# A change to a kernel

A Trainium2 kernel in Tile for eight cores. Each change is traced through the code before it is run; then its result is given, and at the end why.

## The inputs

From the reference program:

~~~python
kernel_name = 'mk_adaln_ffn_d1_seqx_r4_18b7fc'
~~~

The reference program's inputs, by name, type and shape, before any split over the cores:

~~~text
x: bfloat16 [64, 64, 1024]
cond_128: bfloat16 [64, 128]
L0_cond_W0: bfloat16 [128, 128]
L0_cond_b0: bfloat16 [128]
L0_cond_W1: bfloat16 [128, 128]
L0_cond_b1: bfloat16 [128]
L0_cond_W2: bfloat16 [128, 8]
L0_cond_b2: bfloat16 [8]
L0_cond_weight: bfloat16 [8, 64, 64, 1]
L0_cond_bias_k: bfloat16 [8, 64]
L0_ffn_w_gate: bfloat16 [2752, 1024]
L0_ffn_w_up: bfloat16 [2752, 1024]
L0_ffn_w_down: bfloat16 [1024, 2752]
~~~

## The kernel

This version passes the check below.

~~~python
import concourse.bass as bass
import concourse.tile as tile
from concourse import mybir
from concourse.libnrt import PhysicalAddress, get_dma_mask_from_physical, logical_to_physical_core_id
BF = mybir.dt.bfloat16
F32 = mybir.dt.float32
U16 = mybir.dt.uint16
OP = mybir.AluOpType
AF = mybir.ActivationFunctionType
AX = mybir.AxisListType
ET = mybir.EngineType
PS = bass.MemoryType.PSUM
GROUPS = [list(range(8))]
I_DIM = 2752
NEL = I_DIM * 1024
EPS = 1e-5
KB = 1024
def input_shard_spec():
    eight = ("core_a", "core_b", "hbm")
    return {
        "x": (eight, None),
        "cond_128": (eight, None),
        "L0_ffn_w_gate": (eight, None),
        "L0_ffn_w_up": (eight, None),
        "L0_ffn_w_down": (eight, None),
    }
def kernel(tc: tile.TileContext, ins: dict, outs: list) -> None:
    nc = tc.nc
    out = outs[0]
    x, cond = ins["x"], ins["cond_128"]
    w_gate, w_up, w_down = ins["L0_ffn_w_gate"], ins["L0_ffn_w_up"], ins["L0_ffn_w_down"]
    with (
        tc.tile_pool(name="keep", bufs=1) as keep,
        tc.tile_pool(name="big", bufs=1) as big,
        tc.tile_pool(name="psgu", bufs=2, space=PS) as psgu,
        tc.tile_pool(name="pstr", bufs=3, space=PS) as pstr,
        tc.tile_pool(name="pssm", bufs=1, space=PS) as pssm,
        tc.tile_pool(name="dram", bufs=1, space=bass.MemoryType.DRAM) as dram,
        tc.manual_schedule(engines={ET.PE, ET.DVE, ET.Activation, ET.SP, ET.Pool}),
    ):
        inter = keep.tile([128, 22, 512], BF, name="inter")
        x_sb = keep.tile([128, 4, 1024], BF, name="x_sb")
        stD = keep.tile([128, 22, 128], BF, name="stD")
        identb = keep.tile([128, 128], BF, name="identb")
        thr = keep.tile([128, 2], F32, name="thr")
        thrd = keep.tile([128, 2], F32, name="thrd")
        scal = keep.tile([128, 4], F32, name="scal")
        sumg_all = keep.tile([128, 8, 2], F32, name="sumg_all")
        sumd_all = keep.tile([1, 8, 2], F32, name="sumd_all")
        OFF_D = 64 * KB + 22528
        OFF_K = 138 * KB + 512
        hT = big.tile([128, 8, 512], BF, name="hT", offset=OFF_K)
        stA = [big.tile([128, 2, 8, 128], BF, name=f"stA{t}", offset=OFF_K + (8 + 4 * t) * KB) for t in range(2)]
        gts = [big.tile([128, 2, 512], BF, name=f"gt{i}", offset=OFF_K + (16 + 2 * i) * KB) for i in range(3)]
        uqs = [big.tile([128, 2, 512], BF, name=f"uq{i}", offset=OFF_K + (22 + 2 * i) * KB) for i in range(2)]
        stR = big.tile([128, 2, 8, 88], BF, name="stR", offset=OFF_K + 26 * KB)
        Ag = [big.tile([128, 8, 1, 4, 128], BF, name=f"Ag{i}", offset=8 * KB * i) for i in range(2)]
        Au = big.tile([128, 8, 1, 8, 128], BF, name="Au", offset=16 * KB)
        A1 = big.tile([128, 8, 2, 8, 128], BF, name="A1", offset=32 * KB)
        R1 = big.tile([128, 8, 2, 8, 88], BF, name="R1", offset=64 * KB)
        off = OFF_D
        def early(shape, dt, name):
            nonlocal off
            t = big.tile(shape, dt, name=name, offset=off)
            n = 1
            for s in shape[1:]:
                n *= s
            n *= 4 if dt == F32 else 2
            off += (n + 31) // 32 * 32
            return t
        natD = early([128, I_DIM], BF, "natD")
        natDr = early([128, 704], BF, "natDr")
        abd = early([128, I_DIM], BF, "abd")
        ta = early([128, 1024], BF, "ta")
        tb = early([128, 1024], BF, "tb")
        cst = early([128, 2], F32, "cst")
        crow = early([1, 128], F32, "crow")
        accd = early([128, 4], F32, "accd")
        sumd_mine = early([1, 2], F32, "sumd_mine")
        natG = early([128, 2, 1024], BF, "natG")
        natU = early([128, 2, 1024], BF, "natU")
        rstG = early([88, 1024], BF, "rstG")
        rstU = early([88, 1024], BF, "rstU")
        cT = early([128, 8], BF, "cT")
        condn = early([8, 128], BF, "condn")
        W0b = early([128, 128], BF, "W0b")
        W1b = early([128, 128], BF, "W1b")
        W2b = early([128, 8], BF, "W2b")
        bcol = early([128, 2], BF, "bcol")
        b2b = early([1, 8], BF, "b2b")
        wk = early([128, 4, 64], BF, "wk")
        bk = early([8, 64], BF, "bk")
        cg = early([128, 128], F32, "cg")
        identf = early([128, 128], F32, "identf")
        id2 = early([128, 64], BF, "id2")
        id2e = early([128, 64, 8], BF, "id2e")
        oneb = early([128, 1], BF, "oneb")
        ones1 = early([1, 8], F32, "ones1")
        row0 = early([128, 128], BF, "row0")
        aw = early([128, 4, 64], BF, "aw")
        warm = early([128, 512], BF, "warm")
        acc = early([128, 2], F32, "acc")
        ab = [early([128, 1024], BF, f"ab{i}") for i in range(6)]
        gel = early([1, 8], F32, "gel")
        OFF_W = 108 * KB
        Tt = big.tile([128, 4, 4, 256], BF, name="Tt", offset=OFF_W)
        Sb = [big.tile([128, 4, 4, 128], BF, name=f"Sb{i}", offset=OFF_W + 8 * KB + 4 * KB * i) for i in range(3)]
        Fb = [
            [big.tile([128, 256], F32, name=f"F{i}{v}", offset=OFF_W + 20 * KB + 4 * KB * i + KB * v) for v in range(4)]
            for i in range(2)
        ]
        def allgather(cc, k, dst, src, pat):
            inc = cc.remote_dma_broadcast_einops(dst[:], src[:], remote_sem=cc.sems[k], repeat=pat)
            cc.wait_inc(cc.sems[k], inc, acquire=[dst[:]])
        def quant(ap, n, th):
            nc.vector.tensor_scalar(out=ta[:, 0:n], in0=ap, scalar1=-1.0, scalar2=th, op0=OP.mult, op1=OP.is_gt)
            nc.vector.tensor_scalar(out=tb[:, 0:n], in0=ap, scalar1=th, scalar2=None, op0=OP.is_gt)
            nc.vector.tensor_tensor(out=ap, in0=tb[:, 0:n], in1=ta[:, 0:n], op=OP.subtract)
        def transposes(blocks, pt=None, o=0):
            if pt is None:
                pt = pstr.tile([128, 1024], BF, name="tr")
            for ap, kk, wd in blocks:
                nc.tensor.transpose(pt[0:wd, o : o + kk], ap, identb[0:kk, 0:kk])
                o += kk
            return pt
        def own_transposes(nat, t, k0=0, k1=8, pt=None):
            return transposes([(nat[:, t, k * 128 : k * 128 + 128], 128, 128) for k in range(k0, k1)], pt, k0 * 128)
        def rest_transposes(j):
            rst = rstU if j else rstG
            return transposes([(rst[:, k * 128 : k * 128 + 128], 88, 128) for k in range(8)])
        nab = 0
        def absb(src, p, n, dst=None):
            nonlocal nab
            if dst is None:
                dst = ab[nab]
                nab += 1
            nc.vector.tensor_scalar(
                out=dst[0:p, 0:n].bitcast(U16), in0=src.bitcast(U16), scalar1=0x7FFF, scalar2=None, op0=OP.bitwise_and
            )
            return dst
        def colsum(out_ap, src, p, n, first, last):
            cs = [(o, min(128, n - o)) for o in range(0, n, 128)]
            cs.insert(1, cs.pop())
            for i, (o, w) in enumerate(cs):
                nc.tensor.matmul(
                    out_ap[0:w],
                    lhsT=src[0:p, o : o + w],
                    rhs=oneb[0:p, :],
                    start=first and i == 0,
                    stop=last and i == len(cs) - 1,
                )
        with (
            tc.collective(
                replica_groups=GROUPS, shared_outs=[sumg_all[:], Ag[0][:], Ag[1][:], Au[:], A1[:], R1[:], sumd_all[:]], sems=7
            ) as cc,
        ):
            def col(ap):
                return ap.rearrange("(p o) -> p o", o=1)
            nc.vector.memset(warm[:], 0.0)
            nc.vector.memset(ones1[:], 1.0)
            wn = lambda w: w[0:256, :].rearrange("(t p) h -> p t h", p=128)
            nc.sync.dma_start(out=natG[:, 0, :], in_=wn(w_gate)[:, 0, :])
            nc.scalar.dma_start(out=condn[:], in_=cond[:, :])
            nc.sync.dma_start(out=W0b[:], in_=ins["L0_cond_W0"][:, :])
            nc.scalar.dma_start(out=bcol[:, 0:1], in_=col(ins["L0_cond_b0"][:]))
            nc.scalar.dma_start(out=bcol[:, 1:2], in_=col(ins["L0_cond_b1"][:]))
            nc.scalar.activation(out=gel[:], in_=ones1[:], func=AF.Gelu)
            nc.sync.dma_start(out=W1b[:], in_=ins["L0_cond_W1"][:, :])
            nc.sync.dma_start(out=natG[:, 1, :], in_=wn(w_gate)[:, 1, :])
            nc.sync.dma_start(out=b2b[:], in_=ins["L0_cond_b2"][:].rearrange("(o k) -> o k", o=1))
            nc.sync.dma_start(out=rstG[:], in_=w_gate[256:344, :])
            for t in range(2):
                nc.sync.dma_start(out=natU[:, t, :], in_=wn(w_up)[:, t, :])
            nc.sync.dma_start(out=rstU[:], in_=w_up[256:344, :])
            wsrc = ins["L0_cond_weight"][:, :, :, :].rearrange("k o i u -> (k o) (i u)").rearrange("(c p) i -> p c i", p=128)
            nc.sync.dma_start(out=wk[:], in_=wsrc)
            nc.sync.dma_start(out=bk[:], in_=ins["L0_cond_bias_k"][:, :])
            xsrc = x[:, :, :].rearrange("b i h -> (b i) h").rearrange("(m p) h -> p m h", p=128)
            for q in range(2):
                nc.sync.dma_start(out=x_sb[:, :, q * 512 : q * 512 + 512], in_=xsrc[:, :, q * 512 : q * 512 + 512])
            nc.gpsimd.dma_start(out=W2b[:], in_=ins["L0_cond_W2"][:, :])
            nc.gpsimd.memset(identf[:], 0.0)
            nc.gpsimd.affine_select(
                out=identf[:], in_=identf[:], compare_op=OP.not_equal, fill=1.0, base=0, pattern=[[-1, 128]], channel_multiplier=1
            )
            pid_dve = nc.vector.partition_id()
            nc.vector.memset(oneb[:], 1.0)
            nc.vector.memset(cst[:, 0:1], 1.0)
            nc.vector.memset(cst[:, 1:2], -1.0)
            nc.vector.memset(crow[:], 0.5 / NEL)
            nc.vector.memset(row0[:], 0.0)
            for e in range(2):
                nc.vector.memset(row0[64 * e : 64 * e + 1, :], 1.0)
            nc.vector.tensor_copy(out=identb[:], in_=identf[:])
            nc.vector.tensor_add(out=id2[:], in0=identf[:, 0:64], in1=identf[:, 64:128])
            nc.vector.memset(cg[:], 0.5 / NEL)
            nc.gpsimd.tensor_copy(out=id2e[:], in_=id2[:].unsqueeze(2).broadcast_to([128, 64, 8]))
            pid_pe = nc.tensor.partition_id()
            pwm = psgu.tile([128, 512], F32, name="pg")
            def busy(n, w=512):
                for _ in range(n):
                    nc.tensor.matmul(pwm[:, 0:w], lhsT=warm[:, 0:128], rhs=warm[:, 0:w], start=True, stop=True)
            W1 = early([128, 128], F32, "W1")
            W2 = early([128, 8], F32, "W2")
            bc = early([128, 2], F32, "bc")
            b2 = early([1, 8], F32, "b2")
            nc.gpsimd.tensor_copy(out=W2[:], in_=W2b[:])
            nc.gpsimd.tensor_copy(out=b2[:], in_=b2b[:])
            busy(3)
            pc = pssm.tile([128, 8], BF, name="sm")
            nc.tensor.transpose(pc[:], condn[:], identb[0:8, 0:8])
            nc.vector.tensor_copy(out=cT[:], in_=pc[:])
            nc.vector.tensor_copy(out=bc[:, 0:1], in_=bcol[:, 0:1])
            ptg0 = own_transposes(natG, 0, 0, 4)
            p0 = pssm.tile([128, 8], F32, name="sm")
            nc.tensor.matmul(p0[:], lhsT=W0b[:], rhs=cT[:], start=True, stop=True)
            h1 = early([128, 8], F32, "h1")
            nc.scalar.activation(out=h1[:], in_=p0[:], func=AF.Gelu, bias=bc[:, 0:1])
            nc.vector.tensor_copy(out=W1[:], in_=W1b[:])
            nc.vector.tensor_copy(out=bc[:, 1:2], in_=bcol[:, 1:2])
            own_transposes(natG, 0, 4, 8, ptg0)
            p1 = pssm.tile([128, 8], F32, name="sm")
            nc.tensor.matmul(p1[:], lhsT=W1[:], rhs=h1[:], start=True, stop=True)
            h2 = early([128, 8], F32, "h2")
            nc.scalar.activation(out=h2[:], in_=p1[:], func=AF.Gelu, bias=bc[:, 1:2])
            aG0 = absb(natG[:, 0, :], 128, 1024)
            nc.vector.tensor_copy(out=stA[0][:, 0, :, :], in_=ptg0[:].rearrange("p (a b) -> p a b", a=8))
            busy(2, 320)
            p2 = pssm.tile([8, 8], F32, name="sm")
            nc.tensor.matmul(p2[:], lhsT=h2[:], rhs=W2[:], start=True, stop=False)
            nc.tensor.matmul(p2[:], lhsT=ones1[:], rhs=b2[:], start=False, stop=True)
            aG1 = absb(natG[:, 1, :], 128, 1024)
            nmx = early([8, 1], F32, "nmx")
            nc.vector.tensor_reduce(out=nmx[:], in_=p2[:], axis=AX.X, op=OP.max, negate=True)
            ex = early([8, 8], F32, "ex")
            sm = early([8, 1], F32, "sme")
            nc.scalar.activation(out=ex[:], in_=p2[:], func=AF.Exp, bias=nmx[:], accum_out=sm[:])
            ptg1 = own_transposes(natG, 1)
            nc.scalar.copy(out=stA[1][:, 0, :, :], in_=ptg1[:].rearrange("p (a b) -> p a b", a=8))
            aGr = absb(rstG[:], 88, 1024)
            rs = early([8, 1], F32, "rs")
            nc.vector.reciprocal(out=rs[:], in_=sm[:])
            pq = psgu.tile([128, 2], F32, name="pu")
            colsum(pq[:, 0:1], aG0, 128, 1024, True, False)
            colsum(pq[:, 0:1], aG1, 128, 1024, False, False)
            att = early([8, 8], BF, "att")
            nc.vector.tensor_scalar(out=att[:], in0=ex[:], scalar1=rs[:], scalar2=None, op0=OP.mult)
            aU0 = absb(natU[:, 0, :], 128, 1024)
            attb = early([128, 4, 8], BF, "attb")
            attT = early([8, 8], BF, "attT")
            ptr = [rest_transposes(0)]
            colsum(pq[:, 0:1], aGr, 88, 1024, False, True)
            pa = pssm.tile([128, 5, 8], F32, name="sm")
            for c in range(4):
                for u in range(2):
                    nc.tensor.matmul(
                        pa[64 * u : 64 * u + 64, c, :],
                        lhsT=att[:, 2 * c + u : 2 * c + u + 1].broadcast_to([8, 64]),
                        rhs=identb[0:8, 0:8],
                        start=True,
                        stop=True,
                    )
            nc.tensor.matmul(pa[0:8, 4, :], lhsT=att[:], rhs=identb[0:8, 0:8], start=True, stop=True)
            nc.vector.tensor_copy(out=attb[:], in_=pa[:, 0:4, :])
            att3 = early([128, 8], F32, "att3")
            nc.vector.tensor_copy(out=att3[:], in_=pa[:, 3, :])
            nc.vector.tensor_copy(out=attT[:], in_=pa[0:8, 4, :])
            Rc = early([128, 4, 64, 8], BF, "Rc")
            def rc(eng, c, b1=8):
                eng.tensor_tensor(
                    out=Rc[:, c, :, 0:b1],
                    in0=id2e[:, :, 0:b1],
                    in1=attb[:, c, 0:b1].unsqueeze(1).broadcast_to([128, 64, b1]),
                    op=OP.mult,
                )
            rc(nc.gpsimd, 2)
            for bb in range(4, 8):
                nc.scalar.activation(out=Rc[:, 3, :, bb], in_=id2[:], func=AF.Copy, scale=att3[:, bb : bb + 1])
            aU1 = absb(natU[:, 1, :], 128, 1024)
            rc(nc.vector, 0)
            aUr = absb(rstU[:], 88, 1024)
            rc(nc.vector, 1)
            rc(nc.vector, 3, 4)
            ptu0 = own_transposes(natU, 0)
            colsum(pq[:, 1:2], aU0, 128, 1024, True, False)
            ptu1 = own_transposes(natU, 1)
            pbB = psgu.tile([128, 512], F32, name="pg")
            for b in range(8):
                nc.tensor.matmul(
                    pbB[:, b * 64 : b * 64 + 64],
                    lhsT=attT[:, b : b + 1].broadcast_to([8, 128]),
                    rhs=bk[:],
                    start=b == 0,
                    stop=b == 7,
                )
            agbB = early([128, 512], BF, "agbB")
            nc.scalar.copy(out=agbB[:], in_=pbB[:])
            colsum(pq[:, 1:2], aU1, 128, 1024, False, False)
            colsum(pq[:, 1:2], aUr, 88, 1024, False, True)
            nc.vector.tensor_scalar(out=acc[:], in0=pq[:], scalar1=EPS * NEL / 1024, scalar2=None, op0=OP.add)
            allgather(cc, 0, sumg_all, acc, "R p f -> S p R f")
            nc.vector.tensor_copy(out=stR[:, 0, :, :], in_=ptr[0][:, 0:704].rearrange("p (a b) -> p a b", a=8))
            nc.gpsimd.dma_start(out=natD[:], in_=w_down[:, :])
            pid_pool = nc.gpsimd.partition_id()
            pw = [psgu.tile([128, 4, 64], F32, name="pu"), pssm.tile([128, 4, 64], F32, name="sm")]
            order = (0, 2, 1, 3)
            for i, c in enumerate(order):
                for e in range(2):
                    nc.tensor.matmul(
                        pw[e][64 * e : 64 * e + 64, :, :],
                        lhsT=wk[:, c, :],
                        rhs=Rc[:, c, :, :].rearrange("p o (m e) -> p e m o", e=2)[:, e, :, :],
                        start=i == 0,
                        stop=i == 3,
                    )
            ptr.append(rest_transposes(1))
            nc.scalar.copy(out=aw[0:64, :, :], in_=pw[0][0:64, :, :])
            nc.scalar.copy(out=stA[0][:, 1, :, :], in_=ptu0[:].rearrange("p (a b) -> p a b", a=8))
            nc.vector.tensor_copy(out=aw[64:128, :, :], in_=pw[1][64:128, :, :])
            halves = [(t, j, k0) for t in range(2) for j in range(2) for k0 in (0, 4)]
            def cmp(i, buf, sign):
                if i < 8:
                    t, j, k0 = halves[i]
                    nc.vector.tensor_scalar(
                        out=buf[:, i % 2 * 512 : i % 2 * 512 + 512],
                        in0=stA[t][:, j, k0 : k0 + 4, :].rearrange("p a b -> p (a b)"),
                        scalar1=sign,
                        scalar2=thr[:, j : j + 1],
                        op0=OP.mult,
                        op1=OP.is_gt,
                    )
            def own_quant(i):
                if i == 0:
                    cmp(0, ta, -1.0)
                    cmp(0, tb, 1.0)
                else:
                    cmp(i + 1, ta, -1.0)
                t, j, k0 = halves[i]
                f = slice(i % 2 * 512, i % 2 * 512 + 512)
                nc.vector.tensor_tensor(
                    out=stA[t][:, j, k0 : k0 + 4, :].rearrange("p a b -> p (a b)"),
                    in0=tb[:, f],
                    in1=ta[:, f],
                    op=OP.subtract,
                )
                if i == 0:
                    cmp(1, ta, -1.0)
                cmp(i + 1, tb, 1.0)
            agv = agbB[:].rearrange("p (m e o) -> p m e o", m=4, e=2)
            def hmat(q, on_act):
                if q == 3:
                    ph = [pool.tile([128, 2, 4, 64], F32, name=n) for pool, n in ((pstr, "tr"), (pssm, "sm"))]
                else:
                    ph = [psgu.tile([128, 2, 4, 64], F32, name=n) for n in ("pg", "pu")]
                for kk in range(2):
                    k = 2 * q + kk
                    for m in range(4):
                        for e in range(2):
                            nc.tensor.matmul(
                                ph[e][:, kk, m, :],
                                lhsT=x_sb[64 * e : 64 * e + 64, m, k * 128 : k * 128 + 128],
                                rhs=aw[64 * e : 64 * e + 64, m, :],
                                start=kk == 0 and m == 0,
                                stop=kk == 1 and m == 3 and not any(on_act[e]),
                            )
                for kk in range(2):
                    for e in range(2):
                        if on_act[e][kk]:
                            nc.tensor.matmul(
                                ph[e][:, kk, :, :],
                                lhsT=row0[64 * e : 64 * e + 64, :],
                                rhs=agv[64 * e : 64 * e + 64, :, e, :],
                                start=False,
                                stop=kk == 1 or not on_act[e][1],
                            )
                def evacuate(on):
                    for e in range(2):
                        dst = hT[:, 2 * q : 2 * q + 2, :].rearrange("p k (m e o) -> p k m e o", m=4, e=2)[:, :, :, e, :]
                        if on is nc.scalar and all(on_act[e]):
                            nc.scalar.copy(out=dst, in_=ph[e][:])
                            continue
                        for kk in range(2):
                            if on_act[e][kk] != (on is nc.scalar):
                                continue
                            if on is nc.scalar:
                                nc.scalar.copy(out=dst[:, kk, :, :], in_=ph[e][:, kk, :, :])
                            else:
                                nc.vector.tensor_tensor(
                                    out=dst[:, kk, :, :], in0=ph[e][:, kk, :, :], in1=agv[:, :, e, :], op=OP.add
                                )
                return evacuate
            ACT, DVE, MIX = (True, True), (False, False), (False, True)
            ev = hmat(0, (ACT, DVE))
            ev(nc.vector)
            ev(nc.scalar)
            psb = pssm.tile([128, 16], F32, name="sm")
            nc.tensor.matmul(psb[:], lhsT=cg[:], rhs=sumg_all[:].rearrange("p r f -> p (r f)"), start=True, stop=True)
            nc.vector.tensor_reduce(out=thr[:], in_=psb[:].rearrange("p (r f) -> p f r", f=2), axis=AX.X, op=OP.add)
            hmat(1, (ACT, ACT))(nc.scalar)
            hmat(2, (ACT, ACT))(nc.scalar)
            T1, T2, T3, T4 = (Tt[:, i, :, :] for i in range(4))
            B11, B12 = (hT[:, 0:4, n * 256 : n * 256 + 256] for n in range(2))
            B21, B22 = (hT[:, 4:8, n * 256 : n * 256 + 256] for n in range(2))
            sub = lambda eng, o, x0, x1: eng.tensor_tensor(out=o, in0=x0, in1=x1, op=OP.subtract)
            ev = hmat(3, (ACT, MIX))
            own_quant(0)
            allgather(cc, 1, Ag[0], stA[0][:, 0:1, 0:4, :], "R p a b c -> S p R a b c")
            own_quant(1)
            ev(nc.vector)
            ev(nc.scalar)
            nc.scalar.copy(out=stA[1][:, 1, :, :], in_=ptu1[:].rearrange("p (a b) -> p a b", a=8))
            nc.scalar.copy(out=stR[:, 1, :, :], in_=ptr[1][:, 0:704].rearrange("p (a b) -> p a b", a=8))
            allgather(cc, 6, Ag[1], stA[0][:, 0:1, 4:8, :], "R p a b c -> S p R a b c")
            for k in (0, 2):
                sub(nc.gpsimd, T1[:, k : k + 2], B12[:, k : k + 2], B11[:, k : k + 2])
            own_quant(2)
            own_quant(3)
            allgather(cc, 2, Au, stA[0][:, 1:2, :, :], "R p a b c -> S p R a b c")
            for k in (0, 2):
                sub(nc.gpsimd, T3[:, k : k + 2], B22[:, k : k + 2], B12[:, k : k + 2])
            hTf = [hT[:, k, :] for k in range(8)]
            def gate(lg):
                pg = psgu.tile([128, 512], F32, name="pg")
                for k in range(8):
                    nc.tensor.matmul(pg[:], lhsT=lg(k), rhs=hTf[k], start=k == 0, stop=k == 7)
                gs = keep.tile([128, 512], BF, name="gs", bufs=2)
                nc.scalar.copy(out=gs[:], in_=pg[:])
                return gs
            def up(lu):
                pu = psgu.tile([128, 512], F32, name="pu")
                for k in range(8):
                    nc.tensor.matmul(pu[:], lhsT=lu(k), rhs=hTf[k], start=k == 0, stop=k == 7)
                return pu
            def glu(dst, pu, gs):
                nc.vector.tensor_tensor(out=dst, in0=pu[:], in1=gs[:], op=OP.mult)
            def own_glu(t, pu, gs):
                us = keep.tile([128, 512], BF, name="us")
                nc.scalar.copy(out=us[:], in_=pu[:])
                nc.gpsimd.tensor_tensor(out=own_dst(t), in0=us[:], in1=gs[:], op=OP.mult)
            def own_dst(t):
                sv = nc.gpsimd.snap(pid_pool % 8)
                return inter[:, bass.ds(sv * 2 + t, 1), :].rearrange("p a b -> p (a b)")
            gs0 = gate(lambda k: stA[0][:, 0, k, :])
            pu0 = up(lambda k: stA[0][:, 1, k, :])
            own_glu(0, pu0, gs0)
            nc.vector.memset(stD[64:128, 21, :], 0.0)
            own_quant(4)
            own_quant(5)
            own_quant(6)
            own_quant(7)
            allgather(cc, 3, A1, stA[1], "R p a b c -> S p R a b c")
            sub(nc.vector, T2, B22, T1)
            gs1 = gate(lambda k: stA[1][:, 0, k, :])
            def rest_quant(j):
                quant(stR[:, j, :, :].rearrange("p a b -> p (a b)"), 704, thr[:, j : j + 1])
                if j:
                    allgather(cc, 4, R1, stR, "R p a b c -> S p R a b c")
            def down_transposes(g):
                cs = range(g * 8, min(g * 8 + 8, 22))
                pt = pstr.tile([128, 8, 128], BF, name="tr")
                for c in cs:
                    if c < 16:
                        o = 344 * (c // 2) + 128 * (c % 2)
                        src = natD[:, o : o + 128]
                    else:
                        src = natDr[:, (c - 16) * 128 : min((c - 15) * 128, 704)]
                    wd = 128 if c < 21 else 64
                    nc.tensor.transpose(pt[0:wd, c - g * 8, :], src, identb[:])
                if g < 2:
                    nc.scalar.copy(out=stD[:, g * 8 : g * 8 + 8, :], in_=pt[:])
                else:
                    nc.scalar.copy(out=stD[:, 16:21, :], in_=pt[:, 0:5, :])
                    nc.scalar.copy(out=stD[0:64, 21, :], in_=pt[0:64, 5, :])
            def down_abs(i):
                cols = slice(i * 688, i * 688 + 688)
                nc.scalar.activation(out=abd[:, cols], in_=natD[:, cols], func=AF.Abs, accum_out=accd[:, i : i + 1])
            def down_exchange():
                psd = pssm.tile([1, 4], F32, name="sm")
                nc.tensor.matmul(psd[:], lhsT=cst[:, 0:1], rhs=accd[:], start=True, stop=True)
                nc.vector.tensor_reduce(out=sumd_mine[:, 1:2], in_=psd[:], axis=AX.X, op=OP.add)
                nc.vector.tensor_scalar(
                    out=sumd_mine[:, 0:1], in0=sumd_mine[:, 1:2], scalar1=EPS * NEL / 8, scalar2=None, op0=OP.add
                )
                nc.vector.tensor_scalar(
                    out=sumd_mine[:, 1:2], in0=sumd_mine[:, 0:1], scalar1=-1.0, scalar2=None, op0=OP.mult
                )
                allgather(cc, 5, sumd_all, sumd_mine, "R p f -> S p R f")
            def down_scale():
                psb2 = pssm.tile([128, 16], F32, name="sm")
                nc.tensor.matmul(
                    psb2[:], lhsT=crow[:], rhs=sumd_all[:].rearrange("p r f -> p (r f)"), start=True, stop=True
                )
                nc.vector.tensor_reduce(out=thrd[:], in_=psb2[:].rearrange("p (r f) -> p f r", f=2), axis=AX.X, op=OP.add)
            def down_quant(c0, c1):
                quant(stD[:, c0:c1, :].rearrange("p a b -> p (a b)"), (c1 - c0) * 128, thrd[:, 0:1])
            def scales():
                ts = nc.vector.tensor_scalar
                ts(out=scal[:, 0:2], in0=thr[:, 0:2], scalar1=2.0, scalar2=-EPS, op0=OP.mult, op1=OP.add)
                ts(out=scal[:, 2:3], in0=thrd[:, 0:1], scalar1=2.0, scalar2=-EPS, op0=OP.mult, op1=OP.add)
                nc.vector.tensor_tensor(out=scal[:, 3:4], in0=scal[:, 0:1], in1=scal[:, 1:2], op=OP.mult)
                nc.vector.tensor_tensor(out=scal[:, 3:4], in0=scal[:, 3:4], in1=scal[:, 2:3], op=OP.mult)
            R2 = big.tile([128, 8, 1408], BF, name="R2", offset=0)
            def relayout(eng, k, j):
                cp = eng.copy if eng is nc.scalar else eng.tensor_copy
                if j == 0:
                    cp(out=R2[:, k, 0:704].rearrange("p (r i) -> p r i", r=8), in_=R1[:, :, 0, k, :])
                else:
                    cp(out=R2[:, k, 768:1384].rearrange("p (r i) -> p r i", r=7), in_=R1[:, 0:7, 1, k, :])
            def relayout_last():
                nc.scalar.copy(out=R2[:, :, 1384:1408], in_=R1[:, 7, 1, :, 0:24])
                nc.scalar.copy(out=R2[:, :, 704:768], in_=R1[:, 7, 1, :, 24:88])
            ids = {}
            def ident(eng, pid, j):
                if (eng, j) not in ids:
                    ids[eng, j] = eng.snap((pid + j) % 8)
                return ids[eng, j]
            class Task:
                def __init__(self, up_, blocks=None, r2=None, gt=None, dst=None):
                    self.up, self.blocks, self.r2, self.gt, self.dst = up_, blocks, r2, gt, dst
                def lw(self, i, k):
                    if self.r2 is not None:
                        return R2[:, k, self.r2[i] : self.r2[i] + 128]
                    buf, j, q = self.blocks[i]
                    sp = ident(nc.tensor, pid_pe, j)
                    if isinstance(buf, list):
                        buf, k = buf[k // 4], k % 4
                    return buf[:, bass.ds(sp, 1), q, k, :].rearrange("p a b -> p (a b)")
                def A(self, eng, pid, i, h):
                    if self.r2 is not None:
                        return R2[:, 4 * h : 4 * h + 4, self.r2[i] : self.r2[i] + 128]
                    buf, j, q = self.blocks[i]
                    sv = ident(eng, pid, j)
                    if isinstance(buf, list):
                        buf, h = buf[h], 0
                    return buf[:, bass.ds(sv, 1), q, 4 * h : 4 * h + 4, :].rearrange("p a k b -> p (a k) b")
            tasks = []
            def add_pair(gb, ub, dst, at=None):
                gt = keep.tile([128, 2, 512], BF, name="gt", bufs=3) if False else None
                g = Task(False, *gb)
                u = Task(True, *ub, gt=g, dst=dst)
                return g, u
            def slot_dst(j, t):
                def f(eng, pid, c0, c1):
                    sv = ident(eng, pid, j)
                    return inter[:, bass.ds(sv * 2 + t, 1), c0:c1].rearrange("p a b -> p (a b)")
                return f
            def fix_dst(c):
                return lambda eng, pid, c0, c1: inter[:, c, c0:c1]
            r2_at = lambda i: (i * 128, i * 128 + 128)
            prs = []
            for j in (1, 3, 5):
                prs.append(
                    add_pair(
                        ([(Ag, j, 0), (Ag, j + 1, 0)],), ([(Au, j, 0), (Au, j + 1, 0)],), (slot_dst(j, 0), slot_dst(j + 1, 0))
                    )
                )
            prs.append(add_pair(([(Ag, 7, 0), (A1, 7, 0)],), ([(Au, 7, 0), (A1, 7, 1)],), (slot_dst(7, 0), slot_dst(7, 1))))
            for j in (1, 3, 5):
                prs.append(
                    add_pair(
                        ([(A1, j, 0), (A1, j + 1, 0)],), ([(A1, j, 1), (A1, j + 1, 1)],), (slot_dst(j, 1), slot_dst(j + 1, 1))
                    )
                )
            for i in (0, 2):
                prs.append(add_pair((None, r2_at(i)), (None, r2_at(6 + i)), (fix_dst(16 + i), fix_dst(17 + i))))
            g0, u0, g1, u1, g2, u2 = [t for p in prs[0:3] for t in p]
            tasks = [g0, g1, u0, g2, u1, u2] + [t for p in prs[3:] for t in p]
            tasks.append(Task(False, None, (512, 1280)))
            def prep(n):
                if n >= len(tasks):
                    return
                t = tasks[n]
                S = t.S = Sb[n % 3]
                S1, S2, S3, S4 = (S[:, i, :, :] for i in range(4))
                v, g = (nc.vector, pid_dve), (nc.gpsimd, pid_pool)
                sub(nc.gpsimd, S3, t.A(*g, 0, 0), t.A(*g, 1, 0))
                nc.vector.tensor_tensor(out=S1, in0=t.A(*v, 1, 0), in1=t.A(*v, 1, 1), op=OP.add)
                sub(nc.vector, S2, S1, t.A(*v, 0, 0))
                sub(nc.vector, S4, t.A(*v, 0, 1), S2)
            rl = [(k, j) for k in range(8) for j in range(2)]
            sides = []
            def side():
                if sides:
                    relayout(nc.scalar, *sides.pop(0))
            def prod(ps, lw, rhs, start=False):
                for k in range(4):
                    nc.tensor.matmul(
                        ps[:], lhsT=lw(k), rhs=rhs[:, k, :], start=start and k == 0, stop=k == 3, skip_group_check=not start
                    )
            def gated(t, i):
                nc.gpsimd.tensor_tensor(
                    out=t.dst[i](nc.gpsimd, pid_pool, 0, 512), in0=t.q[:, i, :], in1=t.gt.q[:, i, :], op=OP.mult
                )
            def finish(t):
                prod(t.b, lambda k: t.lw(1, 4 + k), T4)
                p1 = t.F[0]
                add = lambda o, x0, x1: nc.vector.tensor_tensor(out=o, in0=x0, in1=x1, op=OP.add)
                add(t.q[:, 1, 0:256], t.b[:], p1[:])
                if t.up:
                    gated(t, 1)
            nq = [0, 0]
            def run(n):
                t = tasks[n]
                S = t.S
                sw = lambda i: lambda k: S[:, i, k, :]
                add = lambda o, x0, x1: nc.vector.tensor_tensor(out=o, in0=x0, in1=x1, op=OP.add)
                a = psgu.tile([128, 256], F32, name="pg")
                c = psgu.tile([128, 256], F32, name="pu")
                t.b = pstr.tile([128, 256], F32, name="tr")
                t.F = Fb[n % 2]
                t.q = (uqs[nq[1] % 2] if t.up else gts[nq[0] % 3])
                nq[t.up] += 1
                p1, p5, V, Q = t.F
                prod(a, lambda k: t.lw(0, k), B11, start=True)
                nc.scalar.copy(out=p1[:], in_=a[:])
                side()
                prod(t.b, sw(1), T2, start=True)
                add(V[:], t.b[:], p1[:])
                prod(c, sw(0), T1, start=True)
                nc.scalar.copy(out=p5[:], in_=c[:])
                side()
                nc.gpsimd.tensor_tensor(out=Q[:], in0=p1[:], in1=p5[:], op=OP.add)
                prep(n + 2 if n else 1)
                if n:
                    finish(tasks[n - 1])
                prod(a, lambda k: t.lw(0, 4 + k), B21)
                nc.scalar.copy(out=t.q[:, 0, 0:256], in_=a[:])
                prod(c, sw(3), B22)
                add(t.q[:, 0, 256:512], c[:], V[:])
                if t.up:
                    gated(t, 0)
                side()
                side()
                prod(t.b, sw(2), T3)
                add(t.q[:, 1, 256:512], t.b[:], Q[:])
                if n == 0:
                    prep(2)
            prep(0)
            sub(nc.vector, T4, B21, T2)
            pu1 = up(lambda k: stA[1][:, 1, k, :])
            own_glu(1, pu1, gs1)
            def step(n):
                run(n)
                if n == 1:
                    nc.gpsimd.tensor_copy(
                        out=natDr[:].rearrange("p (r i) -> p r i", r=8),
                        in_=natD[:].rearrange("p (r i) -> p r i", r=8)[:, :, 256:344],
                    )
                if n in (1, 3):
                    rest_quant(n // 2)
                if n < 4:
                    down_abs(n)
                if 1 <= n < 4:
                    down_transposes(n - 1)
                if n == 4:
                    down_exchange()
                if n == 6:
                    down_scale()
                    scales()
                if 6 <= n < 12:
                    c = (0, 4, 8, 12, 15, 19, 22)
                    down_quant(c[n - 6], c[n - 5])
                if n == 7:
                    sides.extend(rl)
            for n in range(13):
                step(n)
            relayout_last()
        D = big.tile([128, 8, 22, 128], BF, name="D", offset=64 * KB)
        Sd = big.tile([128, 4, 11, 256], BF, name="Sd", offset=22 * KB)
        Td = [
            big.tile([128, 4, 11, 128], BF, name=f"Td{i}", offset=at * KB) for i, at in enumerate((44, 0, 116, 11))
        ]
        p1, p3, xv, xp = (big.tile([128, 512], F32, name=f"dn{i}", offset=(108 + 2 * i) * KB) for i in range(4))
        o = big.tile([128, 4, 1024], BF, name="o", offset=127 * KB + 512)
        dst = out[:, :, :].rearrange("b i h -> (b i) h").rearrange("(r m p) h -> m p r h", r=8, p=128)
        half = [(0, 256), (256, 256)]
        parts = [[(0, 512)], half]
        pieces = []
        for m in range(2):
            pieces.append((m, 0, 0, 512))
            for mm, n in ((m, 1), (m + 2, 1), (m + 2, 0)):
                pieces += [(mm, n, c0, w) for c0, w in parts[m]]
        at = [OFF_K] + [OFF_K + (8 + 4 * i) * KB for i in range(4)] + [56 * KB, 60 * KB]
        allo = [
            dram.tile([128, 8, w], BF, name=f"allo{i}")
            if i < 4
            else big.tile([128, 8, w], BF, name=f"allo{i}", offset=at[i - 4])
            for i, (_, _, _, w) in enumerate(pieces)
        ]
        with (
            tc.collective(replica_groups=GROUPS, shared_outs=[D[:]], sems=1) as cc,
        ):
            allgather(cc, 0, D, stD, "R p a b -> S p R a b")
            def down_S(c0, c1):
                S1, S2, S3, S4 = (Sd[:, i, c0:c1, :] for i in range(4))
                A11, A21 = (inter[:, c0:c1, i * 256 : i * 256 + 256] for i in range(2))
                A12, A22 = (inter[:, 11 + c0 : 11 + c1, i * 256 : i * 256 + 256] for i in range(2))
                nc.vector.tensor_tensor(out=S1, in0=A21, in1=A22, op=OP.add)
                sub(nc.vector, S2, S1, A11)
                sub(nc.vector, S3, A11, A21)
                sub(nc.vector, S4, A12, S2)
            nc.vector.memset(inter[64:128, 21, :], 0.0)
            for n in range(13, 19):
                run(n)
                if n in (15, 16):
                    down_S(2 * n - 30, 2 * n - 28)
                if n == 17:
                    down_S(4, 7)
            pgu = psgu.tile([128, 512], F32, name="pg")
            for k in range(8):
                nc.tensor.matmul(pgu[:], lhsT=R2[:, k, 640:768], rhs=hTf[k], start=k == 0, stop=k == 7)
            sub(nc.vector, Td[0][:, 2:4], D[:, 6:8, 0:11, :], D[:, 2:4, 0:11, :])
            finish(tasks[-1])
            B11, B12 = (D[:, 4 * n : 4 * n + 4, 0:11, :] for n in range(2))
            B21, B22 = (D[:, 4 * n : 4 * n + 4, 11:22, :] for n in range(2))
            T1, T2, T3, T4 = (t[:] for t in Td)
            for i in range(2):
                sub(nc.gpsimd, T1[:, i, :, :], B12[:, i, :, :], B11[:, i, :, :])
            for i in range(3):
                sub(nc.gpsimd, T3[:, i, :, :], B22[:, i, :, :], B12[:, i, :, :])
            gs = keep.tile([128, 512], BF, name="gs", bufs=2)
            nc.scalar.copy(out=gs[0:64, :], in_=pgu[64:128, :])
            q = tasks[-1].q
            nc.vector.tensor_tensor(out=inter[:, 20, :], in0=q[:, 1, :], in1=q[:, 0, :], op=OP.mult)
            down_S(7, 10)
            nc.vector.tensor_tensor(out=inter[0:64, 21, :], in0=pgu[0:64, :], in1=gs[0:64, :], op=OP.mult)
            down_S(10, 11)
        with (
            tc.collective(replica_groups=GROUPS, shared_outs=[a[:] for a in allo], sems=len(pieces)) as cc,
        ):
            def dprod(ps, lw, rhs, c0, w, start=False):
                s0 = c0 // 128
                for c in range(11):
                    nc.tensor.matmul(
                        ps[:],
                        lhsT=lw(c),
                        rhs=rhs[:, s0 : s0 + w // 128, c, :],
                        start=start and c == 0,
                        stop=c == 10,
                        skip_group_check=not start,
                    )
            def scaled_add(x, y, out_):
                nc.vector.scalar_tensor_tensor(
                    out=out_, in0=x, scalar=scal[:, 3:4], in1=y, op0=OP.mult, op1=OP.add
                )
            sent = 0
            def send(ps, base):
                nonlocal sent
                m, n, c0, w = pieces[sent]
                cols = slice(n * 512 + c0, n * 512 + c0 + w)
                scaled_add(ps, base, o[:, m, cols])
                nc.scalar.dma_start(out=dst[m, :, 0, cols], in_=o[:, m, cols])
                send_to_rank0(tc, cc, cc.sems[sent], allo[sent], o[:, m, cols], dst[m, :, 1:8, cols])
                sent += 1
            xs = lambda mm, n, c0, w: x_sb[:, mm, n * 512 + c0 : n * 512 + c0 + w]
            def A(m, i, h):
                t0 = i * 256 + m * 128
                return lambda c: inter[:, 11 * h + c, t0 : t0 + 128]
            def S(m, i):
                return lambda c: Sd[:, i, c, m * 128 : m * 128 + 128]
            banks = {}
            def P1(m):
                banks["a", m] = a = psgu.tile([128, 512], F32, name="pg")
                dprod(a, A(m, 0, 0), B11, 0, 512, start=True)
                nc.scalar.copy(out=p1[:], in_=a[:])
            def P2(m):
                dprod(banks["a", m], A(m, 0, 1), B21, 0, 512)
                send(banks["a", m][:], xs(m, 0, 0, 512))
            def P3(m):
                for c0, w in parts[m]:
                    banks["c", m, c0] = psgu.tile([128, w], F32, name="pu")
                    dprod(banks["c", m, c0], S(m, 3), B22, c0, w, start=True)
            def minus_P3(m):
                scaled_add(p1[:], xs(m + 2, 0, 0, 512), xp[:])
                for c0, w in parts[m]:
                    f = slice(c0, c0 + w)
                    nc.vector.tensor_tensor(out=p3[:, f], in0=p1[:, f], in1=banks["c", m, c0][:], op=OP.subtract)
                for c0, w in parts[m]:
                    f = slice(c0, c0 + w)
                    scaled_add(p3[:, f], xs(m + 2, 1, c0, w), p3[:, f])
            def P6(m):
                for c0, w in parts[m]:
                    f = slice(c0, c0 + w)
                    banks["b", m, c0] = b = pstr.tile([128, w], F32, name="tr")
                    dprod(b, S(m, 1), T2, c0, w, start=True)
                    nc.vector.tensor_tensor(out=xv[:, f], in0=b[:], in1=p1[:, f], op=OP.add)
                    scaled_add(xv[:, f], xs(m, 1, c0, w), xv[:, f])
            def P5(m):
                for c0, w in parts[m]:
                    f = slice(c0, c0 + w)
                    dprod(banks["c", m, c0], S(m, 0), T1, c0, w)
                    send(banks["c", m, c0][:], xv[:, f])
                    scaled_add(banks["c", m, c0][:], p3[:, f], p3[:, f])
            def P7(m):
                for c0, w in parts[m]:
                    dprod(banks["b", m, c0], S(m, 2), T3, c0, w)
                    send(banks["b", m, c0][:], p3[:, c0 : c0 + w])
            def P4(m):
                for c0, w in parts[m]:
                    dprod(banks["b", m, c0], A(m, 1, 1), T4, c0, w)
                    send(banks["b", m, c0][:], xp[:, c0 : c0 + w])
            P1(0)
            sub(nc.vector, T2[:, 0:2], B22[:, 0:2], T1[:, 0:2])
            sub(nc.vector, T2[:, 2:4], B22[:, 2:4], T1[:, 2:4])
            P3(0)
            minus_P3(0)
            P2(0)
            sub(nc.vector, T3[:, 3], B22[:, 3], B12[:, 3])
            sub(nc.vector, T4[:, 0:2], B21[:, 0:2], T2[:, 0:2])
            P6(0)
            sub(nc.vector, T4[:, 2:4], B21[:, 2:4], T2[:, 2:4])
            P5(0)
            P7(0)
            P1(1)
            P4(0)
            P2(1)
            P3(1)
            minus_P3(1)
            P6(1)
            P5(1)
            P7(1)
            P4(1)
def send_to_rank0(tc, cc, sem, allo, src, dst):
    for arm in tc.SwitchCoreId([ET.Pool, ET.SP], n=256):
        node = arm.node_id_4 & 1
        base = arm.logical - arm.logical % 8
        phys = [logical_to_physical_core_id(base + r, node, trn_type="TRN2") for r in range(8)]
        r = arm.logical % 8
        masks = [get_dma_mask_from_physical(p, phys[0]) for p in phys]
        if r == 0:
            cc.wait_entry_barrier(synchronizes=[allo[:]])
            cc.wait_inc(sem, sum(bin(k).count("1") for k in masks[1:]), acquire=[allo[:]])
            tc.nc.sync.dma_start(out=dst, in_=allo[:, 1:8, :])
        else:
            pa = PhysicalAddress.from_phys(phys[0])
            cc.remote_dma(
                allo[:, r, :], src, remote_sem=sem, pid=pa.pnc, routing_id=pa.rid, dma_engine_mask=masks[r]
            )
~~~

## The check

Each version is built for the chip and then run in the instruction-level simulator with its race detector on. The run must end, and the outputs must be finite and agree with the reference within bounds. A version can fail by a data race, a semaphore race, a deadlock, NaN or inf, wrong values, a read of memory that it has not written, or a refusal by the build. The simulator fills memory that was never written with NaN and refuses most reads of bytes that still belong to an earlier tile. Tile gives a tile its slot at its first write; tiles of one tag take their slots in the order in which the code first writes them, while other ready work may be reordered; a deadlock over slots is found when the kernel is built.

## Change 1, to the kernel above

~~~diff
--- before.py
+++ after.py
@@ -70,13 +70,14 @@
             return t
         natD = early([128, I_DIM], BF, "natD")
         natDr = early([128, 704], BF, "natDr")
-        abd = early([128, I_DIM], BF, "abd")
+        abd = early([128, 688], BF, "abd")
         ta = early([128, 1024], BF, "ta")
         tb = early([128, 1024], BF, "tb")
         cst = early([128, 2], F32, "cst")
         crow = early([1, 128], F32, "crow")
         accd = early([128, 4], F32, "accd")
         sumd_mine = early([1, 2], F32, "sumd_mine")
+        natDt = big.tile([128, 22, 4, 32], BF, name="natDt", offset=off)
         natG = early([128, 2, 1024], BF, "natG")
         natU = early([128, 2, 1024], BF, "natU")
         rstG = early([88, 1024], BF, "rstG")
@@ -455,25 +456,27 @@
                 quant(stR[:, j, :, :].rearrange("p a b -> p (a b)"), 704, thr[:, j : j + 1])
                 if j:
                     allgather(cc, 4, R1, stR, "R p a b c -> S p R a b c")
-            def down_transposes(g):
-                cs = range(g * 8, min(g * 8 + 8, 22))
-                pt = pstr.tile([128, 8, 128], BF, name="tr")
-                for c in cs:
-                    if c < 16:
-                        o = 344 * (c // 2) + 128 * (c % 2)
-                        src = natD[:, o : o + 128]
-                    else:
-                        src = natDr[:, (c - 16) * 128 : min((c - 15) * 128, 704)]
-                    wd = 128 if c < 21 else 64
-                    nc.tensor.transpose(pt[0:wd, c - g * 8, :], src, identb[:])
-                if g < 2:
-                    nc.scalar.copy(out=stD[:, g * 8 : g * 8 + 8, :], in_=pt[:])
+            def down_blocks(i):
+                if i < 4:
+                    nc.vector.transpose(
+                        out=natDt[:, 4 * i : 4 * i + 4, :, :].rearrange("p (r u) q o -> p r (u q o)", u=2),
+                        in_=natD[:].rearrange("p (r i) -> p r i", r=8)[:, 2 * i : 2 * i + 2, 0:256],
+                    )
                 else:
-                    nc.scalar.copy(out=stD[:, 16:21, :], in_=pt[:, 0:5, :])
-                    nc.scalar.copy(out=stD[0:64, 21, :], in_=pt[0:64, 5, :])
+                    nc.vector.transpose(
+                        out=natDt[:, 16:22, :, :].rearrange("p c q o -> p (c q o)")[:, 0:704], in_=natDr[:]
+                    )
+            def down_move(c0, c1):
+                for pb in range(4):
+                    for q in range(4):
+                        c = min(c1, 22 if q < 2 else 21)
+                        nc.sync.dma_start(
+                            out=stD[32 * q : 32 * q + 32, c0:c, 32 * pb : 32 * pb + 32],
+                            in_=natDt[32 * pb : 32 * pb + 32, c0:c, q, :],
+                        )
             def down_abs(i):
                 cols = slice(i * 688, i * 688 + 688)
-                nc.scalar.activation(out=abd[:, cols], in_=natD[:, cols], func=AF.Abs, accum_out=accd[:, i : i + 1])
+                nc.scalar.activation(out=abd[:], in_=natD[:, cols], func=AF.Abs, accum_out=accd[:, i : i + 1])
             def down_exchange():
                 psd = pssm.tile([1, 4], F32, name="sm")
                 nc.tensor.matmul(psd[:], lhsT=cst[:, 0:1], rhs=accd[:], start=True, stop=True)
@@ -492,7 +495,8 @@
                 )
                 nc.vector.tensor_reduce(out=thrd[:], in_=psb2[:].rearrange("p (r f) -> p f r", f=2), axis=AX.X, op=OP.add)
             def down_quant(c0, c1):
-                quant(stD[:, c0:c1, :].rearrange("p a b -> p (a b)"), (c1 - c0) * 128, thrd[:, 0:1])
+                f = slice(c0 * 128, min(c1 * 128, I_DIM))
+                quant(natDt[:].rearrange("p c q o -> p (c q o)")[:, f], f.stop - f.start, thrd[:, 0:1])
             def scales():
                 ts = nc.vector.tensor_scalar
                 ts(out=scal[:, 0:2], in0=thr[:, 0:2], scalar1=2.0, scalar2=-EPS, op0=OP.mult, op1=OP.add)
@@ -650,16 +654,20 @@
                     rest_quant(n // 2)
                 if n < 4:
                     down_abs(n)
-                if 1 <= n < 4:
-                    down_transposes(n - 1)
+                if 1 <= n < 6:
+                    down_blocks(n - 1)
                 if n == 4:
                     down_exchange()
                 if n == 6:
                     down_scale()
                     scales()
-                if 6 <= n < 12:
-                    c = (0, 4, 8, 12, 15, 19, 22)
+                if 6 <= n < 11:
+                    c = (0, 5, 10, 14, 18, 22)
                     down_quant(c[n - 6], c[n - 5])
+                if n == 8:
+                    down_move(0, 14)
+                if n == 10:
+                    down_move(14, 22)
                 if n == 7:
                     sides.extend(rl)
             for n in range(13):
~~~

### Trace

1. Diff by hunk.
 - Hunk 1: `abd` shrinks from [128, 2752] to [128, 688]. A new `natDt` [128, 22, 4, 32] bf16 is placed at the current `off` without advancing it, so it lies over `natG` and part of `natU`. Every later `early` tile moves down.
 - Hunk 2: `down_transposes` (PE, `pstr` tag "tr", ACT copies into `stD`) is replaced by `down_blocks` (VectorE transposes into `natDt`) and `down_move` (SP DMAs, `natDt` to `stD`). `down_abs` writes all of `abd` each time.
 - Hunk 3: `down_quant` works on `natDt`, cut at column 2752.
 - Hunk 4: blocks run at n = 1..5, quant at n = 6..10, moves at n = 8 and n = 10.

2. Addresses. `OFF_D` = 65536 + 22528 = 88064. `natD` takes 5504, ending at 93568. `natDr` takes 1408, to 94976. `abd` takes 1376, to 96352. `ta` and `tb` take 2048 each, to 100448. `cst` 32, `crow` 512, `accd` 32 and `sumd_mine` 32 bring the offset to 101056. `natDt` has 22*4*32*2 = 5632 bytes, so it covers 101056..106688. `natG` is 101056..105152 and `natU` 105152..109248. The shift is 5504 - 1376 = 4128 bytes downwards; nothing grows past `OFF_K`.

3. Could `natDt` destroy live data? `natG` and `natU` are read by `own_transposes` and `absb`, all before `own_quant(0)`. The first `natDt` write is `down_blocks(0)` in step 1, long after. A slot goes with the first write and not the `tile()` call, so naming `natDt` before `natG` does not reverse the order; `natG` is written first by its DMA. Tt at 110592 starts above 106688, so those two do not meet. The tiles `ta`, `tb`, `accd`, `crow`, `cst`, which stay live, end at 101056 or below.

4. Does the shift make a slot cycle? New occupants under `Tt` (110592..118784) come from the end of `rstG`, `rstU`, `wk`, `cg`, `id2e`, `row0` (117120..117376), `aw` (117376..117888) and part of `warm`. `Tt` is first written by the Pool `sub(nc.gpsimd, T1[:, k : k + 2], ...)`. The last reads of `aw` and `row0` are in `hmat(3, (ACT, MIX))`, which is earlier in program order. Those PE matmuls need "tr" and "sm" slots: the seventh "tr" tile takes the place of `ptu0`, copied out by `nc.scalar.copy(out=stA[0][:, 1, :, :], ...)` before; nothing they need comes from a later Pool instruction. Pool simply waits for `hmat(3)`, without a cycle.

5. The others under `Sb` and `Fb`: `acc` is at 118912..118944 in `Sb0`, read by allgather 0 well before `prep(0)`. The `ab` tiles run to 131232, over `Sb` and the beginning of `Fb0`; `W1`..`agbB` end at 137344, inside `Fb`. The last read of `agbB` is `ev(nc.vector)` after `hmat(3)`, while `Fb` is first written in `run(0)`. No tile is used after its overlay's first write.

6. `down_abs`: out is `abd[:]`, [128, 688], and in is `natD[:, cols]` of 688 columns; 4*688 = 2752. Four ACT instructions now rewrite the same bytes. ScalarE's queue is strict FIFO, Tile tracks write-after-write, and nobody reads `abd`; `accd` keeps one column per call. Nothing is lost there.

7. `down_blocks` shapes. i = 0: out `natDt[:, 0:4]` as "p r (u q o)" with u = 2 is [128, 2, 256]; u step 128, q step 32, o step 1 merge. In is `natD` as [128, 8, 344], rows 0:2, columns 0:256, also [128, 2, 256]. i = 3: chunks 12..15 and rows 6:8. i = 4: the first 704 columns of chunks 16..21 from `natDr` [128, 704], which is 22 blocks of 32. The Trainium skill says VectorE transposes bf16 in independent 32×32 blocks, SBUF to SBUF; 256 and 704 are multiples of 32, and both operands are bf16 in SBUF. The skill does not say whether a strided outer dimension is refused, and the builder's check for it is not printed; by lines of 256 no block straddles a row.

8. Is the layout right? Blockwise, `natDt[32pb+a, c, q, b] = natD[32pb+b, o(c)+32q+a]`. The move writes `stD[32q+a, c, 32pb+b] = natDt[32pb+a, c, q, b]`. The result is `stD[h, c, p] = natD[p, o(c)+h]`, what the PE transpose gave. For c = 5: i = 1, row r = 2, u = 1, so column 344*2+128, equal to the old `344 * (c // 2) + 128 * (c % 2)`. For c ≥ 16 the source is `natDr[:, (c-16)*128...]`, the same as before.

9. Unwritten bytes: chunk 21 has only q = 0, 1 (columns 2688..2751). Does anything read q = 2, 3? `down_quant` stops at `min(c1 * 128, I_DIM)` = 2752, its last piece being 2304..2752 = 448 wide. `down_move` uses `c = min(c1, 22 if q < 2 else 21)`, so q = 2, 3 stop at chunk 20. `stD[64:128, 21]` comes from the `memset` to 0, whose ternary value is also 0, so skipping its quantisation keeps it equal.

10. Order of quant and move. At n = 6 `down_scale` writes `thrd`, then `down_quant(0, 5)` covers 640 columns (≤ 1024 in `ta`); n = 7 covers 5..10, n = 8 covers 10..14, and then `down_move(0, 14)`. n = 9 covers 14..18, n = 10 covers 18..22, then `down_move(14, 22)`. `down_blocks(4)` at n = 5 precedes all of these. `natDr` is written by Pool at n = 1. Each reader follows its writer in program order, and Tile makes the semaphores.

11. `down_move` DMAs: 32 partitions from dim 0, c by 32 contiguous elements, equal shapes both sides; 32*14 = 448 runs per transfer, far under the descriptor limit, no cast, no transpose. The four pb transfers write adjoining 64-byte runs of the same rows. The Trainium skill's DMA page says runs under 512 B make SDMA do a read-modify-write; it states lost writes only for accumulates and for repeated destination elements, and the byte ranges here are disjoint. SP then meets its later work in program order: nothing DVE needs for n = 8 or n = 10 is issued by SP after the moves.

12. Downstream: `allgather(cc, 0, D, stD, ...)` reads `stD`, written by 32 DMAs and a memset, all tracked. `D` (65536..110592) covers `natDt`; its last reads are the n = 10 DMAs, before the collective that shares `D`, and the release depends on them. Stripping "tr" allocations leaves only one `t.b` per run in that rotation until the down projection, with three slots: less pressure. PE loses its `natD` reads.

13. Weighing: no fault was found. The riskiest new access is the VectorE transpose with a 3-D operand into `natDt` over the old `natG`; the equal [128, 2, 256] shapes and the first write at step 1 close it, with the builder's acceptance of three dimensions as the residual doubt. The second is chunk 21, closed by `22 if q < 2 else 21`. The forecast is that the version passes.

Verdict before the run: it passes the check (chance of passing: 82 in 100).

### Result

The version passed the check.

## Why change 1 passed

A near version deadlocked:

~~~text
concourse.bass_interp.DeadlockException: Deadlock detected!
Tile hT_122 (needed by I-455, InstTensorTensor from kernel.py::389) is waiting for a slot of tag 'offset=141824 bytes=8192 bufs=1 align_bytes=32' of pool 'big' (bufs=1); live tiles on the bytes of that tag's free slots: agbB_388.
Tile pg_485 (needed by I-487, InstMatmult from kernel.py::360) is waiting for a slot of tag 'pg' (without tag= or offset=, a tile's tag is its name) of pool 'psgu' (bufs=2); all of that tag's slots are held by pg_435, pg_461.
If the tiles on a line above must be live at the same time, raise bufs= for their tag or give some of them another tag.
[cut]
~~~

From that version to this one:

~~~diff
--- before.py
+++ after.py
@@ -72,5 +72,4 @@
         natDr = early([128, 704], BF, "natDr")
         abd = early([128, 688], BF, "abd")
-        natDt = early([128, 22, 4, 32], BF, "natDt")
         ta = early([128, 1024], BF, "ta")
         tb = early([128, 1024], BF, "tb")
@@ -79,4 +78,5 @@
         accd = early([128, 4], F32, "accd")
         sumd_mine = early([1, 2], F32, "sumd_mine")
+        natDt = big.tile([128, 22, 4, 32], BF, name="natDt", offset=off)
         natG = early([128, 2, 1024], BF, "natG")
         natU = early([128, 2, 1024], BF, "natU")
~~~

The easiest place to break was the space below `hT`, at `OFF_K` = 141824. In this version `natDt` is placed with `offset=off` through `big.tile`, so `off` does not move. With `abd` cut to 1376 bytes, the chain of `early` tiles runs down to `agbB` at 136320..137344, 4480 bytes short of `hT`.

The near version called `early([128, 22, 4, 32], BF, "natDt")`, which added 5632 bytes. By the code's arithmetic `agbB` then lay at 141952..142976, inside `hT`. The first write of `hT` is likely the `tensor_tensor` of `ev(nc.vector)` after `hmat(0)`. It reads `agv`, a view of `agbB`, so `hT` waits for bytes that its own writer still reads. The message says so: `hT_122`, needed by I-455, waits while `agbB_388` is live. The wait for "pg" likely follows, as evacuation stops.

The overlay itself is safe because `natG` and `natU` are last read before the thresholds exist, while `natDt` is first written by `down_blocks(0)` in step 1 and given its slot then. The `early` tiles still read later, among them `ta`, `tb`, `accd` and `sumd_mine`, end at 101056 or below, where `natDt` begins. The deciding rule, that a tile waits for live tiles on its bytes, comes from the message and the stated slot rule.

The trace in hindsight. The forecast was right. Steps 2, 3 and 5 decided it: `natDt` spans 101056..106688 without advancing `off`, its predecessors there are dead, and `agbB` ends at 137344, below 141824.

Step 4 is false in "New occupants under `Tt` (110592..118784) come from the end of `rstG`, `rstU`, `wk`". Before the change `rstG` stood at 113376..115424, `rstU` at 115424..117472 and `wk` at 118368..118880, so these already lay under `Tt`, `wk` up to 118784. `row0` and `aw` are new there, and their ordering argument holds.

Step 7 left open whether the build takes the three-dimensional transpose; the pass settles that for this build. The chip was not run.

To carry over. When a tile is added to a chain of running offsets, add up the end of the chain in bytes against the next fixed tile, and when it is laid over older tiles instead, check that their last reads come before its first write.
